# A change to a kernel

A Trainium2 kernel in raw Bass. Each change is traced through the code before it is run; then its result is given, and at the end why.

## The inputs

The reference program's inputs, by name, type and shape:

~~~text
L0_attn_x: float32 [16, 256, 128]
L0_attn_w_qkv: float32 [128, 384]
L0_attn_w_out: float32 [128, 128]
L0_attn_b_out: float32 [128]
L0_attn_proj: float32 [16, 8, 32]
L0_ffn_router_w: float32 [8, 128]
L0_ffn_router_b: float32 [8]
L0_ffn_temperature: float32 [1]
L0_ffn_wg: float32 [8, 128, 256]
L0_ffn_wp: float32 [8, 128, 256]
L0_ffn_wo: float32 [8, 256, 128]
~~~

## The kernel

This version passes the check below. Parts that the changes do not touch are left out, as marked.

~~~python
from contextlib import ExitStack
import concourse.bass as bass
from concourse import mybir
F32 = mybir.dt.float32
F32R = mybir.dt.float32r
I32 = mybir.dt.int32
ALU = mybir.AluOpType
ACT = mybir.ActivationFunctionType
AX_X = mybir.AxisListType.X
P = 128
LN_EPS = 1e-5
DEN_EPS = 1e-6
# ... lines 13 to 16 left out
def build_program(nc, x, wqT, wkT, wv, w_out, b_out, proj, router_wT, router_b, temperature, w_expert, out):
    D = wv.shape[0]
    NT = x.shape[1] // D
    NB = NT // 2
    HEADS, F = 16, proj.shape[1]
    HD = D // HEADS
    E = router_wT.shape[1]
    FF = w_expert.shape[2] // 3
# ... lines 25 to 30 left out
    TOPK = 2
    ST = 256
    SLOT_TILES = (NT * P * TOPK - E) // ST + E
    LOOP = 6
    GROUP = 4
    NG = NT // GROUP
# ... lines 37 to 39 left out
    EARLY = 14
# ... lines 41 to 44 left out
    YR = 16
    DX = D + 16
    USED = D + 2
    SPARE = SLOT_TILES * ST
    TOKENS = NT * P
    slots_x = nc.dram_tensor("slots_x", [SLOT_TILES * ST, DX], F32, kind="Internal").ap()
    rows_y = nc.dram_tensor("rows_y", [SLOT_TILES * ST + TOPK * TOKENS, D], F32, kind="Internal").ap()
    with ExitStack() as ctx:
        def sb(name, shape, dt=F32):
            return ctx.enter_context(nc.sbuf_tensor(name, shape, dt))
        def sem(name):
            return ctx.enter_context(nc.semaphore(name))
        ident = sb("ident", [P, P])
        ones = sb("ones", [P, P])
        earlier = sb("earlier", [P, P])
        earlier_r, ones_r = sb("earlier_r", [P, P], F32R), sb("ones_r", [P, P], F32R)
        head_of_row = sb("head_of_row", [P, HEADS])
        chunk_mask = sb("chunk_mask", [P, AUG])
        rank_of_expert = sb("rank_of_expert", [P, E])
        tile_number = sb("tile_number", [P, SLOT_TILES, E])
# ... lines 65 to 71 stand in the diff
        wqT_sb, wkT_sb, wv_sb, w_out_sb = (sb(n, [P, D]) for n in ("wqT_sb", "wkT_sb", "wv_sb", "w_out_sb"))
        b_out_sb = sb("b_out_sb", [P, D])
        proj_sb = sb("proj_sb", [P, F])
        proj_diag = sb("proj_diag", [P, HEADS, F])
        w_feat_high, w_feat_low = (sb(n, [P, 2, FEAT], F32R) for n in ("w_feat_high", "w_feat_low"))
        xnT_high, xnT_low = (sb(n, [P, NT * P], F32R) for n in ("xnT_high", "xnT_low"))
        router_sb = sb("router_sb", [P, E])
        router_b_sb = sb("router_b_sb", [P, E])
        temp_sb = sb("temp_sb", [P, 1])
        temp_lim = sb("temp_lim", [P, 1])
        inv_temp = sb("inv_temp", [P, 1])
        stats = sb("stats", [P, NT, 6])
        moments = sb("moments", [P, NT, 2])
        std = sb("std", [P, NT])
        rstd = sb("rstd", [P, NT])
        shift = sb("shift", [P, NT])
# ... lines 88 to 96 left out
        W = NT * E
        scores = sb("scores", [P, W])
        row_max, row_sum, row_ln = (sb(n, [P, NT]) for n in ("row_max", "row_sum", "row_ln"))
# ... lines 100 to 103 left out
        gate_sum, gate_inv, best_rank = (sb(n, [P, NT]) for n in ("gate_sum", "gate_inv", "best_rank"))
        top = [sb(f"top{k}", [P, NT]) for k in range(TOPK)]
# ... lines 106 to 108 left out
        top_sum, top_inv = sb("top_sum", [P, NT]), sb("top_inv", [P, NT])
        second_weight = sb("second_weight", [P, NT])
        prefix, start = (sb(n, [P, E, NT]) for n in ("prefix", "start"))
# ... lines 112 to 114 left out
        slot_f = [sb(f"slot_f{k}", [P, NT]) for k in range(TOPK)]
        slot_i = [sb(f"slot_i{k}", [P, NT], I32) for k in range(TOPK)]
        past = sb("past", [P, SLOT_TILES, E])
        expert_f = sb("expert_f", [P, SLOT_TILES])
        expert_i = sb("expert_i", [P, SLOT_TILES], I32)
        w_tile = sb("w_tile", [P, LOOP, 3 * FF])
        zeros = w_tile[:, 0, 0:2 * DX]
        x_tile = [sb(f"x_tile{i}", [P, 2, USED]) for i in range(LOOP)]
# ... lines 123 to 128 left out
        row_i = sb("row_i", [P, SLOT_TILES, 2], I32)
        bank = [ctx.enter_context(nc.psum_tensor(f"bank{i}", [P, 512], F32)) for i in range(8)]
        V_BANK, Z_BANK, QT_BANK, KV_BANK, ROUTE_BANK = 0, 1, 5, 6, 7
        ND = CH * AUG
        x_landed = [sem(f"x_landed{g}") for g in range(NG)]
        feature_weights_landed, weights_landed, zeros_landed = (
            sem(n) for n in ("feature_weights_landed", "weights_landed", "zeros_landed"))
        zeros_set, consts_set, ident_set, chunk_mask_set = (
            sem(n) for n in ("zeros_set", "consts_set", "ident_set", "chunk_mask_set"))
        head_set, proj_landed = sem("head_set"), sem("proj_landed")
        stats_done, moments_done, std_done, rstd_done, shift_done = (
            sem(n) for n in ("stats_done", "moments_done", "std_done", "rstd_done", "shift_done"))
        xn_by_pool, xn_by_act = sem("xn_by_pool"), sem("xn_by_act")
        xnT_ready, xnT_copied, scores_ready, base_added = (
            sem(n) for n in ("xnT_ready", "xnT_copied", "scores_ready", "base_added"))
        diag_ready, w_feat_ready, w_feat_copied = sem("diag_ready"), sem("w_feat_ready"), sem("w_feat_copied")
        w_feat_split, xnT_rounded, xnT_split = sem("w_feat_split"), sem("xnT_rounded"), sem("xnT_split")
        z_ready, z_negmax, z_shifted, feat_ready = (
            sem(n) for n in ("z_ready", "z_negmax", "z_shifted", "feat_ready"))
        v_ready, v_copied, ones_set, kv_ready, kv_masked = (
            sem(n) for n in ("v_ready", "v_copied", "ones_set", "kv_ready", "kv_masked"))
        qT_ready, qT_copied, nd_ready, den_step, att_ready = (
            sem(n) for n in ("qT_ready", "qT_copied", "nd_ready", "den_step", "att_ready"))
        attT_ready, attT_copied, proj_ready, acc_added = (
            sem(n) for n in ("attT_ready", "attT_copied", "proj_ready", "acc_added"))
        route_step = sem("route_step")
        row_shifted, row_exped, row_summed, row_lned, row_normed = (
            sem(n) for n in ("row_shifted", "row_exped", "row_summed", "row_lned", "row_normed"))
        cols_in, col_maxed, col_summed, col_lned, col_normed, rows_in = (
            sem(n) for n in ("cols_in", "col_maxed", "col_summed", "col_lned", "col_normed", "rows_in"))
        gates_summed = sem("gates_summed")
        gate_half, gate_quarter = sb("gate_half", [P, W // 2]), sb("gate_quarter", [P, W // 4])
        gates_exped, mask_ready, counts_ready, slots_ready, experts_ready = (
            sem(n) for n in ("gates_exped", "mask_ready", "counts_ready", "slots_ready", "experts_ready"))
        scattered = [sem(f"scattered{i}") for i in range(FLIGHT)]
# ... lines 164 to 169 stand in the diff
        xT_ready, up_ready, relu_done, hidden_ready, y_ready, y_copied = (
            sem(n) for n in ("xT_ready", "up_ready", "relu_done", "hidden_ready", "y_ready", "y_copied"))
        plane_landed = [[sem(f"plane{k}_landed{g}") for g in range(NG)] for k in range(TOPK)]
        added_by_pool, added_by_dve = sem("added_by_pool"), sem("added_by_dve")
        out_stored = sem("out_stored")
        N_FEATURE_WEIGHTS, N_WEIGHTS = 3, 5
        def routing_tile(j):
            return (j % 2) * NB + j // 2
        def by_tile(t):
            return t[:, :].rearrange("p (i e) -> p i e", e=E)
        def by_expert(t):
# ... lines 181 to 183 left out
        def over_tiles(t, n):
            return t[:, :].unsqueeze(1).broadcast_to([P, n, t.shape[1]])
        def xnT(j):
            return v_aug[:, j, 0:P]
        def xnT_group(g):
            return v_aug[:, g * GROUP:(g + 1) * GROUP, 0:P]
        def v_group(g):
            return v_aug[:, g * GROUP:(g + 1) * GROUP, :].rearrange("p j (c a) -> p (j c) a", a=AUG)
# ... lines 192 to 197 left out
        def late(v, n):
            return not isinstance(v, int) or v >= n
        def attend_early(engine, step, ahead_of_last=None):
            step(-1, -1, 1, back=False, tail=False, route=True)
            step(0, 0, 0, tail=False, route=True)
            for b in range(1, EARLY):
                if b == EARLY - 1 and ahead_of_last:
                    ahead_of_last()
                step(b, b // 2, b % 2)
        def attend_late(step):
            for b in range(EARLY, NB + 1):
                step(b, b // 2, b % 2, front=b + 1 < NB, back=b < NB)
        def ahead(n, q, r):
            return LOOP * q + r + n, q + (r + n) // LOOP, (r + n) % LOOP
        def y_tile(r, t):
            return xn[:, 2 * (r % YR) + t, 0:D]
        def y_plane(k, g):
            whole = (xn, w_tile)[k][:, :, :].rearrange("p j d -> p (j d)")
            return whole[:, g * GROUP * D:(g + 1) * GROUP * D]
# ... lines 217 to 220 left out
        def store_group(engine, g, added, before):
            engine.wait_ge(added, TOPK * (before + 1))
            cols = slice(g * GROUP * D, (g + 1) * GROUP * D)
            engine.dma_start(out[:, cols], acc[:, g * GROUP:(g + 1) * GROUP, :].rearrange("p j d -> p (j d)"))\
                .then_inc(out_stored, 16)
        def combine(engine, k, g, added, before):
# ... lines 227 to 229 left out
            tiles = acc[:, g * GROUP:(g + 1) * GROUP, :].rearrange("p j d -> p (j d)")
            engine.tensor_tensor(tiles, y_plane(k, g), tiles, ALU.add).then_inc(added, 1)
        def exists(k):
            return not isinstance(k, int) or k < SLOT_TILES
        def experts(engine, step):
            for k in range(LOOP):
                step(k // LOOP, k % LOOP)
            last = (SLOT_TILES - LOOP + 1) // LOOP
            with engine.Fori(1, last) as q:
                for r in range(LOOP):
                    step(q, r)
            for k in range(LOOP * last, SLOT_TILES):
                step(k // LOOP, k % LOOP)
        block = ctx.enter_context(nc.Block())
        @block.sync
        def _(sp):
            for g in range(NG):
                cols = slice(g * GROUP * D, (g + 1) * GROUP * D)
                sp.dma_start(acc[:, g * GROUP:(g + 1) * GROUP, :].rearrange("p j d -> p (j d)"),
                             x[:, cols]).then_inc(x_landed[g], 16)
            for dst, src in ((wv_sb[:, :], wv), (w_out_sb[:, :], w_out), (b_out_sb[:, :], b_out.broadcast_to([P, D])),
                             (router_b_sb[:, :], router_b.broadcast_to([P, E])),
                             (temp_sb[:, :], temperature.broadcast_to([P, 1]))):
                sp.dma_start(dst, src).then_inc(weights_landed, 16)
            sp.wait_ge(zeros_set, 1)
            ZR = ST * SLOT_TILES // P
            for r in range(0, ZR, 2):
                rows = slots_x.rearrange("(p r) d -> p (r d)", p=P)
                sp.dma_start(rows[:, r * DX:(r + 2) * DX], zeros).then_inc(zeros_landed, 16)
            expert_reg = sp.alloc_register("expert_reg")
            xs = slots_x.rearrange("(k t p) d -> k p t d", t=2, p=P)
# ... lines 261 to 266 stand in the diff
            def load_weights(k, q, r):
                sp.reg_load(expert_reg, expert_i[0:1, bass.ds(k, 1)])
                e = bass.ds(sp.snap(expert_reg, min_val=0, max_val=E - 1), 1)
                if late(k, LOOP):
                    sp.wait_ge(y_ready, k - LOOP + 1)
                sp.dma_start(w_tile[:, r, :], w_expert[e, :, :].rearrange("a p n -> (a p) n"))\
                    .then_inc(w_landed[r], 16)
            def expert_step(q, r):
                weights, rows = ahead(LOOP - 1, q, r), ahead(4, q, r)
                if exists(weights[0]) and late(weights[0], LOOP):
                    load_weights(*weights)
                if exists(rows[0]):
                    load_rows(*rows)
            sp.wait_ge(zeros_landed, 16 * (ST * SLOT_TILES // P // 2))
            sp.wait_ge(experts_ready, 1)
            for k in range(LOOP):
                load_weights(*ahead(k, 0, 0))
            for i in range(FLIGHT):
                sp.wait_ge(scattered[i], 16 * NT * TOPK // FLIGHT)
            for k in range(4):
                load_rows(*ahead(k, 0, 0))
            experts(sp, expert_step)
            for n in range(YR):
                r = (SLOT_TILES + n) % YR
                sp.wait_ge(y_sent[r], 2 * 16 * len(range(r, SLOT_TILES, YR)))
            planes = rows_y[SPARE:SPARE + TOPK * TOKENS, :].rearrange("(k p j) d -> k p (j d)", k=TOPK, p=P)
            for n in range(NG // 2):
                for g in (n, NG // 2 + n):
                    for k in range(TOPK):
                        sp.dma_start(y_plane(k, g), planes[k, :, g * GROUP * D:(g + 1) * GROUP * D])\
                            .then_inc(plane_landed[k][g], 16)
            for g in range(NG // 2):
                store_group(sp, g, added_by_pool, g)
            sp.wait_ge(out_stored, 16 * (NG + 1))
        @block.gpsimd
        def _(pool):
            def row_after(k, first, end):
                pool.iota(xn[:, first:end, D], pattern=[[1, end - first]], base=SPARE + k * TOKENS + first,
                          channel_multiplier=NT, allow_small_or_imprecise_dtypes=True).then_inc(meta_set, 1)
# ... lines 306 to 335 left out
            row_after(0, 0, NT)
            pool.iota(spare_row[:, :], pattern=[[P, 2 * SLOT_TILES]], base=0, channel_multiplier=1,
# ... lines 338 to 341 left out
            pool.iota(tile_number[:, :, :], pattern=[[ST, SLOT_TILES], [0, E]], base=0, channel_multiplier=0,
                      allow_small_or_imprecise_dtypes=True).then_inc(consts_set, 1)
            for g in range(NG):
                pool.wait_ge(rstd_done, g + 1)
                for t in range(GROUP - BY_ACT):
                    j = g * GROUP + t
                    ins = pool.tensor_scalar(xn[:, j, 0:D], acc[:, j, :], moments[:, j, 0:1], rstd[:, j:j + 1],
                                             ALU.subtract, ALU.mult)
                ins.then_inc(xn_by_pool, 1)
            for g in range(NG):
                cols = slice(g * GROUP * P, (g + 1) * GROUP * P)
                pool.wait_ge(xnT_copied, g + 1)
                pool.tensor_copy(by_token_tile(xnT_high[:, cols]), xnT_group(g)).then_inc(xnT_rounded, 1)
                pool.wait_ge(xnT_rounded, g + 1)
                pool.tensor_tensor(by_token_tile(xnT_low[:, cols]), xnT_group(g), by_token_tile(xnT_high[:, cols].bitcast(F32)),
                                   ALU.subtract)\
                    .then_inc(xnT_split, 1)
            def set_ones(g):
                pool.wait_ge(v_ready, g + 1)
                pool.wait_ge(xnT_split, g + 1)
                pool.memset(v_group(g)[:, :, VC:AUG], 1.0).then_inc(ones_set, 1)
            def half_tile(n):
                return n // 2, slice(n % 2 * D // 2, (n % 2 + 1) * D // 2)
# ... lines 365 to 373 stand in the diff
            for g in range(NG - 2):
                set_ones(g)
            pool.wait_ge(gates_exped, 1)
            parts = by_tile(gate_exp)
            for n in range(3):
                half, to = E >> (n + 1), (gate_half, gate_quarter, gate_sum)[n]
                if n >= 1:
                    pool.wait_ge(gates_summed, n)
                to = to[:, :].rearrange("p (i e) -> p i e", e=half)
                pool.tensor_tensor(to, parts[:, :, 0:half], parts[:, :, half:2 * half], ALU.add).then_inc(gates_summed, 1)
                parts = to
            pool.wait_ge(gates_summed, 3)
            pool.tensor_scalar(gate_sum[:, :], gate_sum[:, :], GATE_EPS, None, ALU.add).then_inc(gates_summed, 1)
            for g in range(NG - 2, NG):
                set_ones(g)
            pool.wait_ge(zeros_landed, 16 * (ST * SLOT_TILES // P // 2))
            pool.wait_ge(weights_set, TOPK)
            for k in range(TOPK):
                pool.wait_ge(slots_ready, k + 1)
                for j in range(NT):
                    i = routing_tile(j)
                    n = k * NT + j
                    if k == 1 and j == 0:
                        second_choice(0, SETTLED, 0)
                    if k == 1 and j == SETTLED:
                        second_choice(SETTLED, NT, 1)
                    if n >= FLIGHT:
                        pool.wait_ge(scattered[n % FLIGHT], 16 * (n // FLIGHT))
                    pool.wait_ge(z_shifted, 4 * LOOP_FROM - LEAD + 8 * n // PER_TWO)
                    pool.indirect_dma_start(slots_x, bass.IndirectOffsetOnAxis(slot_i[k][:, i:i + 1], 0),
# ... lines 404 to 422 stand in the diff
                    combine(pool, k, n, added_by_pool, n)
        CONSTS = 9
        @block.tensor
        def _(pe):
            def feature_weights():
                pe.wait_ge(diag_ready, 1)
                diag = proj_diag[:, :, :].rearrange("p h f -> p (h f)")
                pe.matmul(bank[2][:, :], wkT_sb[:, :], diag, start=True, stop=True).then_inc(w_feat_ready, 1)
                pe.matmul(bank[3][:, :], wqT_sb[:, :], diag, start=True, stop=True).then_inc(w_feat_ready, 1)
            def keep_warm(n, free_bank):
                for _ in range(n):
                    pe.matmul(bank[free_bank][:, 0:P], ones[:, :], ones[:, :], start=True, stop=True)
            def transposes(g):
# ... lines 436 to 439 left out
                for t in range(GROUP):
                    mm = pe.transpose(bank[g % 2][:, t * P:(t + 1) * P], xn[:, g * GROUP + t, 0:D], ident[:, :])
                mm.then_inc(xnT_ready, 1)
            def router(g):
                pe.wait_ge(xnT_copied, g + 1)
                for t in range(GROUP):
                    j = g * GROUP + t
# ... lines 447 to 455 left out
            for g in range(NG):
# ... lines 457 to 462 left out
            def z(n, f):
                if n == 0:
                    pe.wait_ge(xnT_split, f // 2 + 1)
                if late(f, 1):
                    pe.wait_ge(z_shifted, 4 * f + n - 3)
                to, half, qk = bank[Z_BANK + n][:, :], n % 2, n // 2
                pe.matmul(to, xT(xnT_high, f, half), w_feat_high[:, qk, :], start=True, stop=False)
                pe.matmul(to, xT(xnT_high, f, half), w_feat_low[:, qk, :], start=False, stop=False)
                pe.matmul(to, xT(xnT_low, f, half), w_feat_high[:, qk, :], start=False, stop=True).then_inc(z_ready, 1)
            def values(g):
                if g == 0:
                    pe.wait_ge(weights_landed, 16 * N_WEIGHTS)
                if g >= 2:
                    pe.wait_ge(v_copied, g - 1)
                for t in range(GROUP):
                    mm = pe.matmul(v_bank(g)[:, t * P:(t + 1) * P], xnT(g * GROUP + t), wv_sb[:, :], start=True, stop=True)
                mm.then_inc(v_ready, 1)
            def kv(b, par):
                pe.wait_ge(feat_ready, 4 * b + 2)
                pe.wait_ge(v_copied, NG - 1 if b == 0 else NG)
                pe.wait_ge(ones_set, b // 2 + 1)
                if late(b, 1):
# ... lines 485 to 490 stand in the diff
                                       v_aug[:, 2 * b + h, c * AUG:(c + 1) * AUG], start=(h == 0), stop=(h == 1))
                mm.then_inc(kv_ready, 1)
            def qT(h, b, par, route):
                pe.wait_ge(feat_ready, 4 * b + 3 + h)
                if h == 1 and route:
                    pe.wait_ge(qT_copied, 2 * b + 1)
                elif h == 1:
                    pe.wait_ge(slots_ready, TOPK)
                    pe.wait_ge(qT_copied, 2 * b)
                elif late(b, 2):
                    pe.wait_ge(acc_added, b - 1)
# ... lines 502 to 528 left out
            def route_link(n):
                part = n % 5
                if n < 0:
                    router(NG - 1)
# ... lines 533 to 549 left out
                        mm = pe.transpose(bank[ROUTE_BANK][:, W + h * P:W + (h + 1) * P],
                                          col_log[:, h * P:(h + 1) * P], ident[:, :])
                    mm.then_inc(rows_in, 1)
            def step(b, b_half, par, front=True, back=True, tail=True, route=False):
                f, f_par = b + 1, 1 - par
                link = LINKS * f if route else None
                if route and b < 0:
                    route_link(link - 1)
                if front:
                    z(0, f)
                if route and b >= 0:
# ... lines 561 to 569 stand in the diff
                    z(2, f)
                    route_link(link + 3)
                    route_link(link + 4)
                    z(3, f)
                    route_link(link + 5)
                    route_link(link + 6)
                if back:
                    if route:
                        values(NG - 2)
                        values(NG - 1)
                    kv(b, par)
                if tail:
                    attention_T(b - 1)
                if not front and back:
# ... lines 584 to 593 stand in the diff
                    keep_warm(3, Z_BANK)
                if back:
                    numden(b, par)
            pe.wait_ge(xnT_copied, NG)
            pe.wait_ge(w_feat_split, 2)
            attend_early(pe, step)
            def rows_T(k, q, r):
                pe.wait_ge(rows_landed[r], 16 * (q + 1))
                if late(k, 2):
                    pe.wait_ge(xT_low_ready, k - 1)
                for t in range(2):
                    mm = pe.transpose(bank[r % 2][:, t * P:(t + 1) * P], x_tile[r][:, t, 0:D], ident[:, :])
                mm.then_inc(xT_ready, 1)
            def up(k, q, r):
                par = r % 2
                pe.wait_ge(xT_low_ready, k + 1)
                pe.wait_ge(w_low_ready, k + 1)
                if late(k, 2):
                    pe.wait_ge(hidden_ready, k - 1)
                for half in range(2):
                    for c in range(FC):
                        cols = slice(half * FF + c * P, half * FF + (c + 1) * P)
                        to = bank[2 + 2 * half + par][:, c * ST:(c + 1) * ST]
                        pe.matmul(to, w_high[par][:, cols], xT_high[par][:, :], start=True, stop=False)
                        pe.matmul(to, w_high[par][:, cols], xT_low[par][:, :], start=False, stop=False)
                        mm = pe.matmul(to, w_low[par][:, cols], xT_high[par][:, :], start=False, stop=True)
                    mm.then_inc(up_ready, 1)
            def down(k, q, r):
# ... lines 622 to 627 stand in the diff
                        mm = pe.matmul(bank[6 + r % 2][:, t * D:(t + 1) * D], hidden[r % 2][:, c, t * P:(t + 1) * P],
                                       w_tile[:, r, at:at + D], start=(c == 0), stop=(c == FC - 1))
                mm.then_inc(y_ready, 1)
            def expert_step(q, r):
                if exists(ahead(2, q, r)[0]):
                    rows_T(*ahead(2, q, r))
                if exists(ahead(1, q, r)[0]):
                    up(*ahead(1, q, r))
                down(*ahead(0, q, r))
            pe.wait_ge(z_shifted, 4 * (EARLY + 1))
            pe.wait_ge(acc_added, EARLY - 1)
# ... lines 639 to 643 left out
            pe.wait_ge(att_ready, EARLY)
            experts(pe, expert_step)
            attend_late(step)
        @block.scalar
        def _(act):
# ... lines 649 to 653 left out
            def root(g):
                act.wait_ge(moments_done, g + 1)
                tiles = slice(g * GROUP, (g + 1) * GROUP)
                act.activation(std[:, tiles], moments[:, tiles, 1], ACT.Sqrt, bias=eps_tile[:, :])\
                    .then_inc(std_done, 1)
            def normalise(g):
                act.wait_ge(shift_done, g + 1)
                for j in range((g + 1) * GROUP - BY_ACT, (g + 1) * GROUP):
                    ins = act.activation(xn[:, j, 0:D], acc[:, j, :], ACT.Identity, bias=shift[:, j:j + 1],
                                         scale=rstd[:, j:j + 1])
                ins.then_inc(xn_by_act, 1)
# ... lines 665 to 667 left out
            for g in range(NG + 2):
                if g < NG:
                    root(g)
                if 1 <= g <= NG:
# ... lines 672 to 675 left out
            def features(n, f, par):
                act.wait_ge(z_shifted, 4 * f + n + 1)
                if late(f, 2):
# ... lines 679 to 687 left out
            def copy_qT(h, b, route):
                act.wait_ge(qT_ready, 2 * b + h + 1)
                if late(b, 1):
                    act.wait_ge(nd_ready, b)
                act.copy(qT_sb[h][:, :], bank[qT_bank(h, route)][:, :]).then_inc(qT_copied, 1)
            def copy_attT(b):
                act.wait_ge(attT_ready, b + 1)
                if late(b, 1):
# ... lines 696 to 717 left out
            def step(b, b_half, par, front=True, back=True, tail=True, route=False):
# ... lines 719 to 725 left out
                if front:
                    features(0, f, f_par)
                links(1, 2)
                if front:
# ... lines 730 to 734 left out
                if back and route:
                    copy_values(NG - 2)
                    copy_values(NG - 1)
# ... lines 738 to 743 left out
                if front and not route:
                    features(2, f, f_par)
                if front:
                    features(3, f, f_par)
            def rows_high(k, q, r):
                act.wait_ge(xT_ready, k + 1)
                if late(k, 2):
                    act.wait_ge(up_ready, 2 * k - 2)
                act.copy(xT_high[r % 2][:, :], bank[r % 2][:, 0:ST]).then_inc(xT_high_ready, 1)
            def weights_high(k, q, r):
                act.wait_ge(w_landed[r], 16 * (q + 1))
                act.copy(w_high[r % 2][:, :], w_tile[:, r, 0:2 * FF]).then_inc(w_high_ready, 1)
            def first_weights_high():
                for k in range(2):
                    weights_high(k, 0, k)
            def relu(k, q, r):
                act.wait_ge(up_ready, 2 * k + 1)
# ... lines 761 to 777 stand in the diff
            act.wait_ge(added_by_dve, TOPK * (NG // 2))
            for b in range(NB - 2, NB):
                act.wait_ge(acc_added, b + 1)
                act.dma_start(out[:, 2 * b * D:2 * (b + 1) * D], acc[:, 2 * b:2 * b + 2, :].rearrange("p j d -> p (j d)"))\
                    .then_inc(out_stored, 16)
        @block.vector
        def _(dve):
            dve.memset(chunk_mask[:, :], 0.0).then_inc(chunk_mask_set, 1)
            dve.wait_ge(chunk_mask_set, 1)
            for m in range(HC):
                rows = slice(F * m, F * (m + 1))
                dve.memset(chunk_mask[rows, HD * m:HD * (m + 1)], 1.0).then_inc(chunk_mask_set, 1)
                dve.memset(chunk_mask[rows, VC + m:VC + m + 1], 1.0).then_inc(chunk_mask_set, 1)
            def statistics(g):
                dve.wait_ge(x_landed[g], 16)
                for t in range(GROUP):
                    ins = dve.bn_stats(stats[:, g * GROUP + t, :], acc[:, g * GROUP + t, :])
                ins.then_inc(stats_done, 1)
                dve.wait_ge(stats_done, g + 1)
                for t in range(GROUP):
                    ins = dve.bn_aggr(moments[:, g * GROUP + t, :], stats[:, g * GROUP + t, :])
                ins.then_inc(moments_done, 1)
            def scale_and_shift(g):
                tiles = slice(g * GROUP, (g + 1) * GROUP)
                dve.wait_ge(std_done, g + 1)
                dve.reciprocal(rstd[:, tiles], std[:, tiles]).then_inc(rstd_done, 1)
                dve.wait_ge(rstd_done, g + 1)
                dve.scalar_tensor_tensor(shift[:, tiles], moments[:, tiles, 0], -1.0, rstd[:, tiles],
                                         ALU.mult, ALU.mult).then_inc(shift_done, 1)
            dve.wait_ge(proj_landed, 16)
            dve.wait_ge(head_set, 3)
            dve.tensor_tensor(proj_diag[:, :, :], over_tiles(proj_sb, HEADS), wide(head_of_row, F), ALU.mult)\
                .then_inc(diag_ready, 1)
            for g in range(NG + 1):
                if g < NG:
# ... lines 813 to 828 left out
            def z_shift(n, f):
                dve.wait_ge(z_negmax, 4 * f + n + 1)
                if late(f, 1):
                    dve.wait_ge(feat_ready, 4 * f + n - 3)
                dve.tensor_tensor(z_sb[n][:, :].rearrange("p (h f) -> p h f", f=F), args(n), wide(neg_max[n], F),
                                  ALU.add).then_inc(z_shifted, 1)
            def mask_kv(b, par):
                dve.wait_ge(kv_ready, b + 1)
                if late(b, 2):
                    dve.wait_ge(nd_ready, b - 1)
                dve.tensor_tensor(kv_sb[par][:, :, :], bank[KV_BANK][:, 0:CH * AUG].rearrange("p (c a) -> p c a", c=CH),
                                  over_tiles(chunk_mask, CH), ALU.mult).then_inc(kv_masked, 1)
            nd = bank[KV_BANK][:, ND:ND + 2 * CH * AUG].rearrange("p (c a) -> p c a", a=AUG)
            def denominators(b):
                dve.wait_ge(nd_ready, b + 1)
                dve.tensor_scalar(den[:, :, :], nd[:, :, VC:AUG], DEN_EPS, None, ALU.add).then_inc(den_step, 1)
            def invert(b):
                dve.wait_ge(den_step, 2 * b + 1)
                dve.reciprocal(inv_den[:, :, :], den[:, :, :]).then_inc(den_step, 1)
            def divide(b):
                dve.wait_ge(den_step, 2 * b + 2)
                if late(b, 1):
                    dve.wait_ge(attT_ready, b)
                dve.tensor_tensor(att[:, :].rearrange("p (c m d) -> p c m d", c=2 * CH, m=HC),
                                  nd[:, :, 0:VC].rearrange("p c (m d) -> p c m d", m=HC),
                                  inv_den[:, :, :].unsqueeze(3).broadcast_to([P, 2 * CH, HC, HD]), ALU.mult)\
                    .then_inc(att_ready, 1)
# ... lines 856 to 863 stand in the diff
            own = [0]
            def settle(ins):
                own[0] += 1
                ins.then_inc(route_step, 1)
                dve.wait_ge(route_step, own[0])
            def choose(k, values):
                settle(dve.tensor_reduce(top[k][:, :], by_tile(values), AX_X, ALU.max))
                settle(dve.tensor_tensor(by_tile(is_best), by_tile(values), wide(top[k], E), ALU.is_equal))
                settle(dve.tensor_tensor(by_tile(ranked), by_tile(is_best), over_tiles(rank_of_expert, NT), ALU.mult))
                settle(dve.tensor_reduce(best_rank[:, :], by_tile(ranked), AX_X, ALU.max))
                settle(dve.tensor_tensor(by_tile(chosen[k]), by_tile(ranked), wide(best_rank, E), ALU.is_equal))
            def route_link(n):
                it, part = n // 5, n % 5
                if n < 5 * SINKHORN_ITERS:
                    if part == 0:
                        if it == 0:
                            dve.wait_ge(scores_ready, NG)
                            settle(dve.scalar_tensor_tensor(
                                by_tile(scores), bank[ROUTE_BANK][:, 0:W].rearrange("p (i e) -> p i e", e=E),
                                inv_temp[:, :], over_tiles(router_b_sb, NT), ALU.mult, ALU.add))
# ... lines 884 to 891 left out
                    elif part == 1:
                        dve.wait_ge(row_exped, it + 1)
                        dve.tensor_reduce(row_sum[:, :], by_tile(row_exp), AX_X, ALU.add).then_inc(row_summed, 1)
# ... lines 895 to 902 left out
                    elif part == 4:
                        dve.wait_ge(col_lned, it + 1)
                        dve.tensor_scalar(col_log[:, :], bank[ROUTE_BANK][:, 0:W], col_negmax[:, :], col_ln[:, :],
                                          ALU.add, ALU.subtract).then_inc(col_normed, 1)
# ... lines 907 to 909 left out
                elif n == 5 * SINKHORN_ITERS + 1:
                    settle(dve.scalar_tensor_tensor(rest[:, :], chosen[0][:, :], -4.0, gate_exp[:, :], ALU.mult, ALU.add))
                    choose(1, rest)
                    dve.tensor_tensor(by_expert(mask), by_tile(chosen[0]), by_tile(chosen[1]), ALU.add).then_inc(mask_ready, 1)
# ... lines 914 to 916 left out
            def share():
                dve.wait_ge(gates_summed, 4)
                settle(dve.reciprocal(gate_inv[:, :], gate_sum[:, :]))
                for k in range(TOPK):
                    settle(dve.tensor_tensor(top[k][:, :], top[k][:, :], gate_inv[:, :], ALU.mult))
                settle(dve.scalar_tensor_tensor(top_sum[:, :], top[0][:, :], GATE_EPS, top[1][:, :], ALU.add, ALU.add))
                settle(dve.reciprocal(top_inv[:, :], top_sum[:, :]))
                dve.wait_ge(meta_set, 1)
                dve.tensor_tensor(in_token_order(xn, D + 1), in_routing_order(top[0]), in_routing_order(top_inv), ALU.mult)\
                    .then_inc(weights_set, 1)
                dve.tensor_tensor(second_weight[:, :], top[1][:, :], top_inv[:, :], ALU.mult).then_inc(weights_set, 1)
            def place():
                dve.wait_ge(counts_ready, 1)
                totals = by_expert(bank[ROUTE_BANK][:, W:2 * W])
                settle(dve.tensor_tensor_scan(prefix[:, :, :].rearrange("p e i -> p (e i)"), bank[ROUTE_BANK][:, W - 1:2 * W - 1],
                                              scan_keep[:, :, :].rearrange("p e i -> p (e i)"), 0.0, ALU.add, ALU.mult))
                settle(dve.scalar_tensor_tensor(padded_i[:, :], prefix[:, :, NT - 1], float(ST - 1), totals[:, NT - 1, :],
                                                ALU.add, ALU.add))
                settle(dve.tensor_scalar(whole_i[:, :], padded_i[:, :], -ST, None, ALU.bitwise_and))
                settle(dve.tensor_tensor_scan(end_slot[:, :], ones[:, 0:E], whole_i[:, :], 0.0, ALU.mult, ALU.add))
                settle(dve.tensor_tensor(first_slot[:, :], end_slot[:, :], whole_i[:, :], ALU.subtract))
                settle(dve.tensor_tensor(start[:, :, :], prefix[:, :, :], wide(first_slot, NT), ALU.add))
                settle(dve.tensor_tensor(by_tile(position), by_expert(bank[ROUTE_BANK][:, 0:W]),
                                         start[:, :, :].rearrange("p e i -> p i e"), ALU.add))
                for k in range(TOPK):
                    settle(dve.tensor_tensor(picked[k][:, :], chosen[k][:, :], position[:, :], ALU.mult))
                    settle(dve.tensor_reduce(slot_f[k][:, :], by_tile(picked[k]), AX_X, ALU.add))
                    dve.tensor_copy(slot_i[k][:, :], slot_f[k][:, :]).then_inc(slots_ready, 1)
                settle(dve.tensor_tensor(past[:, :, :], tile_number[:, :, :], over_tiles(end_slot, SLOT_TILES), ALU.is_ge))
                settle(dve.tensor_reduce(expert_f[:, :], past[:, :, :], AX_X, ALU.add))
                dve.tensor_scalar(expert_i[:, :], expert_f[:, :], float(E - 1), None, ALU.min).then_inc(experts_ready, 1)
            def step(b, b_half, par, front=True, back=True, tail=True, route=False):
                f = b + 1
                link = LINKS * f if route else None
                divides = tail and not (isinstance(b, int) and b == EARLY)
# ... lines 952 to 957 left out
                if front:
# ... lines 959 to 961 left out
                if front and not route:
                    z_max(1, f)
                if front:
# ... lines 965 to 969 left out
                if front:
# ... lines 971 to 975 left out
                if front:
# ... lines 977 to 979 left out
                if front:
# ... lines 981 to 983 left out
                if front:
# ... lines 985 to 995 left out
                if front and not route:
# ... lines 997 to 1001 left out
            settle(dve.reciprocal(inv_temp[:, :], temp_lim[:, :]))
            settle(dve.tensor_scalar(router_b_sb[:, :], router_b_sb[:, :], inv_temp[:, :], None, ALU.mult))
            def rows_low(k, q, r):
                dve.wait_ge(xT_high_ready, k + 1)
                dve.tensor_tensor(xT_low[r % 2][:, :], bank[r % 2][:, 0:ST], xT_high[r % 2][:, :].bitcast(F32),
                                  ALU.subtract).then_inc(xT_low_ready, 1)
            def multiply(k, q, r):
                dve.wait_ge(relu_done, k + 1)
                dve.wait_ge(up_ready, 2 * k + 2)
                if late(k, 2):
                    dve.wait_ge(y_ready, k - 1)
                dve.tensor_tensor(hidden[r % 2][:, :, :].rearrange("p c s -> p (c s)"), bank[4 + r % 2][:, :],
                                  gate_act[r % 2][:, :], ALU.mult).then_inc(hidden_ready, 1)
            def copy_y(k, q, r):
                dve.wait_ge(y_ready, k + 1)
# ... lines 1017 to 1026 stand in the diff
                    dve.wait_ge(up_ready, 2 * k - 2)
                dve.tensor_tensor(w_low[r % 2][:, :], w_tile[:, r, 0:2 * FF], w_high[r % 2][:, :].bitcast(F32),
                                  ALU.subtract).then_inc(w_low_ready, 1)
            def first_weights_low():
                for k in range(2):
                    weights_low(k, 0, k)
            def expert_step(q, r):
                if exists(ahead(2, q, r)[0]):
                    rows_low(*ahead(2, q, r))
                    weights_low(*ahead(2, q, r))
                if exists(ahead(1, q, r)[0]):
                    multiply(*ahead(1, q, r))
                copy_y(*ahead(0, q, r))
            attend_early(dve, step, first_weights_low)
            denominators(EARLY - 1)
            invert(EARLY - 1)
            divide(EARLY - 1)
            for k in range(2):
                rows_low(k, 0, k)
            multiply(0, 0, 0)
            dve.wait_ge(base_added, 2 * NT)
            for k in range(SLOT_TILES):
                expert_step(k // LOOP, k % LOOP)
            def combine_group(n):
                dve.wait_ge(acc_added, GROUP // 2 * (NG // 2 + n + 1))
                for k in range(TOPK):
# ... lines 1053 to 1058 stand in the diff
            divide(NB - 1)
            combine_group(1)
            combine_group(2)
            dve.wait_ge(acc_added, NB - 1)
            for k in range(TOPK):
                combine(dve, k, NG - 1, added_by_dve, NG // 2 - 1)
            dve.wait_ge(added_by_dve, TOPK * (NG // 2))
            add_projection(NB - 1)
def kernel(L0_attn_x, L0_attn_w_qkv, L0_attn_w_out, L0_attn_b_out, L0_attn_proj, L0_ffn_router_w, L0_ffn_router_b,
           L0_ffn_temperature, L0_ffn_wg, L0_ffn_wp, L0_ffn_wo):
    import numpy as np
# ... lines 1070 to 1072 left out
    B, T, D = x.shape
    NT = B * T // P
    w_qkv = np.asarray(L0_attn_w_qkv)
    wg, wp, wo = (np.asarray(a) for a in (L0_ffn_wg, L0_ffn_wp, L0_ffn_wo))
    E, _, FF = wg.shape
    wo_rows = wo.reshape(E, FF // P, P, D).transpose(0, 2, 1, 3).reshape(E, P, FF // P * D)
    arrays = {
        "x_dram": x.reshape(NT, P, D).transpose(1, 0, 2).reshape(P, NT * D),
# ... lines 1081 to 1094 left out
    out = nc.dram_tensor("out_dram", (P, NT * D), F32, kind="ExternalOutput").ap()
# ... lines 1096 to 1098 left out
    return got.reshape(P, NT, D).transpose(1, 0, 2).reshape(B, T, D)
~~~

## The check

Each version is built for the chip and then run in the instruction-level simulator with its race detector on. The run must end, and the outputs must be finite and agree with the reference within bounds. A version can fail by a data race, a semaphore race, a deadlock, NaN or inf, wrong values, a read of memory that it has not written, or a refusal by the build. The simulator fills memory that was never written with NaN and refuses most reads of bytes that still belong to an earlier tile.

## Change 1, to the kernel above

~~~diff
--- before.py
+++ after.py
@@ -65,7 +65,7 @@
         scan_keep = sb("scan_keep", [P, E, NT])
         spare_row = sb("spare_row", [P, 2 * SLOT_TILES])
         eps_tile = sb("eps_tile", [P, 1])
-        gap = sb("gap", [P, 2 * SLOT_TILES])
+        gap = sb("gap", [P, SLOT_TILES])
         acc = sb("acc", [P, NT, D])
         xn = sb("xn", [P, NT, DX])
         v_aug = sb("v_aug", [P, NT, CH * AUG])
@@ -164,6 +164,7 @@
         w_landed = [sem(f"w_landed{i}") for i in range(LOOP)]
         rows_landed = [sem(f"rows_landed{i}") for i in range(LOOP)]
         y_sent = [sem(f"y_sent{i}") for i in range(YR)]
+        y_by_act = sem("y_by_act")
         meta_set, weights_set, bias_added = sem("meta_set"), sem("weights_set"), sem("bias_added")
         w_high_ready, w_low_ready, xT_high_ready, xT_low_ready = (
             sem(n) for n in ("w_high_ready", "w_low_ready", "xT_high_ready", "xT_low_ready"))
@@ -261,6 +262,7 @@
             def load_rows(k, q, r):
                 if late(k, LOOP):
                     sp.wait_ge(y_copied, k - LOOP + 1)
+                    sp.wait_ge(y_by_act, k - LOOP + 1)
                 sp.dma_start(x_tile[r][:, :, :],
                              xs[bass.ds(k, 1), :, :, 0:USED].rearrange("a p t d -> (a p) t d"))\
                     .then_inc(rows_landed[r], 16)
@@ -365,9 +367,9 @@
             def add_xn(n):
                 j, cols = half_tile(n)
                 pool.tensor_tensor(acc[:, j, cols], acc[:, j, cols], xn[:, j, cols], ALU.add).then_inc(base_added, 1)
-            def add_bias(g):
-                tiles = acc[:, g * GROUP:(g + 1) * GROUP, :]
-                pool.tensor_tensor(tiles, tiles, over_tiles(b_out_sb, GROUP), ALU.add).then_inc(bias_added, 1)
+            def add_bias(n):
+                j, cols = half_tile((n + 4 * (EARLY - 1)) % (2 * NT))
+                pool.tensor_tensor(acc[:, j, cols], acc[:, j, cols], b_out_sb[:, cols], ALU.add).then_inc(bias_added, 1)
             pool.wait_ge(weights_landed, 16 * N_WEIGHTS)
             pool.wait_ge(xn_by_pool, NG)
             pool.wait_ge(xn_by_act, NG)
@@ -404,19 +406,19 @@
                                             xn[:, j, :], None).then_inc(scattered[n % FLIGHT], 16)
                     add_xn(n)
             def send_rows(k):
-                pool.wait_ge(y_copied, k + 1)
                 for t in range(2):
+                    pool.wait_ge((y_copied, y_by_act)[t], k + 1)
                     pool.indirect_dma_start(rows_y, bass.IndirectOffsetOnAxis(row_i[:, k, t:t + 1], 0), y_tile(k, t), None)\
                         .then_inc(y_sent[k % YR], 16)
-                    pool.memset(gap[:, 2 * k + t:2 * k + t + 1], 0.0)
+                    n = 2 * k + t
+                    for piece in range(n * NT // SLOT_TILES, (n + 1) * NT // SLOT_TILES):
+                        add_bias(piece)
+                pool.memset(gap[:, k:k + 1], 0.0)
             pool.wait_ge(base_added, 2 * NT)
-            for g in range(NG):
-                pool.wait_ge(acc_added, min(GROUP // 2 * (g + 1), EARLY - 1))
-                add_bias(g)
             pool.wait_ge(acc_added, EARLY - 1)
             for k in range(SLOT_TILES):
                 send_rows(k)
-            pool.wait_ge(bias_added, NG)
+            pool.wait_ge(bias_added, 2 * NT)
             pool.wait_ge(acc_added, GROUP // 2 * (NG // 2))
             for n in range(NG // 2):
                 for k in range(TOPK):
@@ -485,6 +487,7 @@
                     pe.wait_ge(att_ready, b)
                 if isinstance(b, int) and b == EARLY:
                     pe.wait_ge(y_copied, SLOT_TILES)
+                    pe.wait_ge(y_by_act, SLOT_TILES)
                 for c in range(CH):
                     for h in range(2):
                         mm = pe.matmul(bank[KV_BANK][:, c * AUG:(c + 1) * AUG], feat[par][h][:, c * P:(c + 1) * P],
@@ -561,9 +564,6 @@
                     route_link(link - 1)
                 if front:
                     z(1, f)
-                if front and not route:
-                    z(2, f)
-                    z(3, f)
                 if route:
                     for n in range(3):
                         route_link(link + n)
@@ -584,10 +584,14 @@
                     keep_warm(3, ROUTE_BANK)
                 if back:
                     qT(0, b, par, route)
+                if front and not route:
+                    z(2, f)
                 if back:
                     qT(1, b, par, route)
                 if route and back:
                     route_link(link + LINKS)
+                if front and not route:
+                    z(3, f)
                 if tail:
                     project(b - 1, last=not back, route=route)
                 if not front and back:
@@ -622,6 +626,7 @@
                 pe.wait_ge(hidden_ready, k + 1)
                 if late(k, 2):
                     pe.wait_ge(y_copied, k - 1)
+                    pe.wait_ge(y_by_act, k - 1)
                 for t in range(2):
                     for c in range(FC):
                         at = 2 * FF + c * D
@@ -761,17 +766,24 @@
                 if late(k, 2):
                     act.wait_ge(hidden_ready, k - 1)
                 act.activation(gate_act[r % 2][:, :], bank[2 + r % 2][:, :], ACT.Relu).then_inc(relu_done, 1)
+            def copy_y(k, q, r):
+                act.wait_ge(y_ready, k + 1)
+                if late(k, YR):
+                    act.wait_ge(y_sent[k % YR], 2 * 16 * (k // YR))
+                act.mul(y_tile(k, 1), bank[6 + r % 2][:, D:2 * D], x_tile[r][:, 1, D + 1:D + 2]).then_inc(y_by_act, 1)
             def expert_step(q, r):
                 if exists(ahead(2, q, r)[0]):
                     rows_high(*ahead(2, q, r))
                     weights_high(*ahead(2, q, r))
                 if exists(ahead(1, q, r)[0]):
                     relu(*ahead(1, q, r))
+                copy_y(*ahead(0, q, r))
             attend_early(act, step, first_weights_high)
             for k in range(2):
                 rows_high(k, 0, k)
             relu(0, 0, 0)
-            experts(act, expert_step)
+            for k in range(SLOT_TILES):
+                expert_step(k // LOOP, k % LOOP)
             attend_late(step)
             for n in range(NG // 2 - 1):
                 store_group(act, NG // 2 + n, added_by_dve, n)
@@ -856,8 +868,8 @@
             def add_projection(b):
                 dve.wait_ge(proj_ready, b + 1)
                 dve.wait_ge(base_added, 4 * b + 4)
-                if b == EARLY - 1:
-                    dve.wait_ge(bias_added, NG)
+                if late(b, EARLY - 1):
+                    dve.wait_ge(bias_added, 2 * NT - 4 * (EARLY - 1))
                 tiles = acc[:, bass.ds(2 * b, 2), :]
                 dve.tensor_tensor(tiles, bank[QT_BANK][:, 0:2 * P].rearrange("p (t d) -> p t d", t=2), tiles, ALU.add)\
                     .then_inc(acc_added, 1)
@@ -1017,10 +1029,8 @@
                 if late(k, YR):
                     dve.wait_ge(y_sent[k % YR], 2 * 16 * (k // YR))
                 dve.tensor_tensor(row_i[:, k, :], x_tile[r][:, :, D], spare_row[:, 2 * k:2 * k + 2], ALU.max)
-                for t in range(2):
-                    ins = dve.tensor_scalar(y_tile(k, t), bank[6 + r % 2][:, t * D:(t + 1) * D],
-                                            x_tile[r][:, t, D + 1:D + 2], None, ALU.mult)
-                ins.then_inc(y_copied, 1)
+                dve.tensor_scalar(y_tile(k, 0), bank[6 + r % 2][:, 0:D], x_tile[r][:, 0, D + 1:D + 2], None, ALU.mult)\
+                    .then_inc(y_copied, 1)
             def weights_low(k, q, r):
                 dve.wait_ge(w_high_ready, k + 1)
                 if late(k, 2):
@@ -1053,6 +1063,7 @@
                     combine(dve, k, NG // 2 + n, added_by_dve, n)
             for b in range(EARLY, NB):
                 step(b, b // 2, b % 2, front=b + 1 < NB)
+            dve.wait_ge(bias_added, 2 * NT)
             combine_group(0)
             denominators(NB - 1)
             invert(NB - 1)
~~~

### Trace

1. Diff by hunk.
- `gap` becomes `[P, SLOT_TILES]`.
- Semaphore `y_by_act` is added.
- SP `load_rows` also waits on `y_by_act`.
- `add_bias` works on half tiles of `acc`.
- `send_rows` waits per `t`, runs bias pieces, and does one memset. The final wait is `bias_added >= 2 * NT`.
- PE `kv` at `EARLY` also waits on `y_by_act`.
- PE `z(2)` and `z(3)` move behind `qT(0)` and `qT(1)`.
- PE `down` waits on `y_by_act`.
- ACT gains `copy_y` (bank 6/7 columns D:2D, `x_tile[r]`, `xn`), and its expert loop is unrolled.
- DVE `add_projection` waits on another `bias_added` count.
- DVE `copy_y` keeps only t = 0.
- DVE waits for all bias before `combine_group(0)`.

2. Sizes. Three halvings of E down to 1 give E = 8. Bank 7 holds `0:2*W` in 512 columns, and W = 256 with NT = 32 fits that and `EARLY = 14`. Then NB = 16, NG = 8 and SLOT_TILES = 8184 // 256 + 8 = 39. D = P = 128 by the transposes. `gap[:, k:k + 1]` ends at 39, inside its new shape.

3. Does the bias loop cover each half tile once? For n = 0, `range(0, 0)` is empty. For n = 1, `range(0, 1)` gives piece 0. For n = 77, 77*32//39 = 63 and 78*32//39 = 64, so it gives piece 63. There are 64 pieces, which matches `2 * NT`. Piece 0 goes to half tile 52 and piece 11 to 63. Piece 12 wraps to 0, and piece 63 goes to 51.

4. Do the bias writes meet a projection write on `acc`? `pool.wait_ge(acc_added, EARLY - 1)` is 13, so projections 0..12, half tiles 0..51, are complete before any piece. Pieces 0..11 cover 52..63, the tiles of b = 13, 14 and 15. `add_projection` for b >= 13 waits for 64 - 52 = 12. Only Pool increments `bias_added`, in its queue order, so 12 means exactly those pieces. Later pieces touch tiles 0..25, which projections 13..15 do not. The `add_xn` writes are ahead of `base_added` 64, which Pool waits on. Each piece keeps its partitions, so the Skill page on GPSIMD cores gives no hazard between cores here.

5. Combination. Pool waits for `bias_added` 64 and `acc_added` 8 before groups 0..3, tiles 0..15. DVE waits for 64 before `combine_group(0)`, and groups 4..7 follow. Stores wait on the added counts. This part is ordered. No cycle arises, since Pool needs only `y_copied`, `y_by_act` and 13 early projections to finish the pieces.

6. May ACT write `xn` too early? `y_tile(0, 1)` is `xn[:, 1, 0:D]`. DVE has `dve.wait_ge(base_added, 2 * NT)`, but `multiply(0, 0, 0)` stands before it, so `y_ready` 1 can precede base 64. The last Pool reads of tile 1 by `add_xn` are n = 2 and 3. PE waits `acc_added` 13 before the experts, and `add_projection(12)` waited `base_added` 52, so these two are done. The scatter reads of tile 1 are done too: SP waits on every `scattered[i]` before rows land. ACT at k = 1 needs `hidden_ready` 2, which lies behind the DVE wait for 64. The suspicion closes.

7. Reuse of the y ring. At k = 16 ACT waits `y_sent[0] >= 32`, both sends of k = 0. At k = 38 it waits `y_sent[6] >= 64`, the sends of 6 and 22. Pool waits `y_copied` for t = 0 and `y_by_act` for t = 1. `row_i` is written on DVE ahead of the instruction that increments `y_copied`, and Pool waits for that before both sends.

8. Reuse of `x_tile` and banks. `load_rows(6)` waits for 1 on both semaphores, which covers the DVE and ACT reads of slot 0. `down(2)` waits for 1 on both before writing bank 6. `kv(14)` waits for 39 on both, and the `qT` uses of bank 7 follow it on PE. ACT's operands are an fp32 PSUM input, a `[P,1]` SBUF scale and an SBUF output. The same engine already takes an AP scale in `normalise`.

9. Does a cycle appear in the expert loop? `down(k)` needs `y_by_act` k-1, that is ACT `copy_y(k-2)`. ACT reaches it after `rows_high(k)`, `weights_high(k)` and `relu(k-1)`. PE issues `rows_T(k)` and `up(k-1)` in its step k-2, before `down(k)`. SP `load_rows(k+4)` needs `y_by_act` k-1, already behind. Nothing here closes a loop.

10. Does moving z form one? For b = 13, f = 14, PE now runs z(0), z(1), kv(13), attention_T(12), qT(0), z(2), qT(1), z(3), project(12). `z(3)` waits `z_shifted` 4f = 56, counts of earlier features. `qT(1)` waits `qT_copied` 26 and `feat_ready` 56, also earlier. `attention_T` needs the division of b-1. If DVE divided only after maximum 2 of f, both would stop. The DVE order at lines 952 to 983 is left out, so the printed lines neither show that nor exclude it. `project` stays behind z(3), so `add_projection` keeps its relation.

11. Do the two y copies touch one PSUM bank together? DVE waits `y_ready` k+1 and reads `bank[6 + r % 2][:, 0:D]`. ACT waits `y_ready` k+1 and reads `bank[6 + r % 2][:, D:2 * D]`. At k = 0 both read bank 6 on all 128 partitions, at k = 1 bank 7, at k = 38 (r = 2) bank 6. Neither waits on the other's semaphore: `y_by_act` is awaited by SP, Pool and PE, and `y_copied` likewise. DVE may be held at k = 0 by `base_added`, and ACT by relu, but that is timing. Disjoint columns do not help: the Trainium skill's PSUM page measures ScalarE read with VectorE read in one bank and quadrant as a collision, disjoint columns included. The earlier kernel had DVE do both halves, so this pairing is new.

12. Other bank pairs. `rows_low` still waits for `xT_high_ready`, which keeps ACT and DVE apart on banks 0 and 1. `multiply` waits for `relu_done`. These show bank sharing ordered by semaphores everywhere else in the expert loop, unlike the new pair.

13. Weighing. Bias pieces, y ring, bank reuse and waits close. The DVE order for z(2) stays unseen. The unordered reads of bank 6/7 by ACT and DVE start at the first expert tiles and recur 39 times. The forecast is a PSUM bank conflict, with the reservation that both accesses are reads of disjoint columns, which a detector that looks only for writes would let through.

Verdict before the run: it fails with a data race (chance of passing: 45 in 100).

### Result

The version failed with a data race.

~~~text
PsumBankConflict: PSUM bank conflict (core 0): Activation READ(bank6) and the earlier DVE READ(bank6) both use PSUM bank 6, partitions 0-31, and nothing orders them: the earlier instruction is DVE instruction #350 and engine Activation is only synchronized with DVE instructions through #345.
Prior Instruction I-4739 : DVE TensorScalarPtr out=[dt.float32@xn_set:[[4608, 128], [1, 128]]] in=[dt.float32@bank6_set:[[512, 128], [1, 128]], dt.float32@x_tile0_set+129:[[260, 128], [1, 1]]] op0=AluOpType.mult reverse0=False op1=AluOpType.bypass reverse1=False apply_transpose=False is_tensor_scalar_addr=False is_scalar_tensor_tensor=False is_tensor_tensor_scan=False negate_second_output=False  update:S[y_copied]++1
Current Instruction I-3560 : ACT Activation wait:S[y_ready]>=1 out=[dt.float32@xn_set+144:[[4608, 128], [1, 128]]] in=[dt.float32@bank6_set+128:[[512, 128], [1, 128]], 0, dt.float32@x_tile0_set+259:[[260, 128], [1, 1]], 0] func=ActivationFunctionType.Identity  update:S[y_by_act]++1
~~~

## Trying a fix

Step 11 found it: DVE #350, the t = 0 copy incrementing `y_copied`, reads bank 6; ACT I-3560 waits only `y_ready` 1, which leaves ACT synchronized through #345. ACT must wait for `y_copied` k+1; the one line orders both banks at every k.

~~~diff
--- before.py
+++ after.py
@@ -769,4 +769,5 @@
             def copy_y(k, q, r):
                 act.wait_ge(y_ready, k + 1)
+                act.wait_ge(y_copied, k + 1)
                 if late(k, YR):
                     act.wait_ge(y_sent[k % YR], 2 * 16 * (k // YR))
~~~

ACT's read of bank 6 or 7 now follows DVE's, and `down(k+2)` already waits for both. The new risk is a cycle: DVE `copy_y(k)` needs `rows_high(k+2)`, `weights_high(k+2)` and `relu(k+1)`, all ahead of ACT's wait, and at k >= 16 only sends of k-16. None closes. The late attention steps, partly left out, could still hide a second fault after the experts, which lowers the chance somewhat. Chance of passing: 87 in 100.

The patched version passed the check.

The run confirms that `act.wait_ge(y_copied, k + 1)` orders the two reads and that no cycle or second fault follows in the simulator; the patched version was not run on a chip. The patch cures the fault. It gives up the overlap of the two halves of one tile: ACT still copies t = 1, but only behind DVE's copy. The late attention steps, which the forecast left open, passed as well.

## Why change 1 failed

The deciding rule is on the Trainium skill's PSUM page: two engines must be ordered per bank and quadrant, even read against read and at disjoint columns. In the passing kernel DVE alone read both halves, so its queue kept them on one engine. A chip would be exposed to harm when the reads overlap: the page measured `PSUM_COLLISION` on 20 of 20 executes for overlapping ScalarE and VectorE reads, with mostly wrong data. This kernel on a chip: not run.

The trace in hindsight. The forecast was right, and step 11 decided it. Step 12 is false in part: it counts `multiply` waiting for `relu_done` as ordered bank sharing, but `relu` reads `bank[2 + r % 2]` and `multiply` reads `bank[4 + r % 2]`, so that pair shares no bank. The verdict does not rest on it. The recounted numbers hold: 8184 // 256 + 8 = 39, pieces 0 to 63, 64 - 52 = 12, `y_sent[6]` at 64 for k = 38, `z_shifted` 56. The stride 4608 = 32 * 144 in the message confirms NT = 32, which step 2 had inferred. The "`qT` uses of bank 7" in step 8 rest on the unprinted `qT_bank`. The result settles the doubt in step 13: the checker does object to two reads of disjoint columns. Step 10 left open whether moving z(2) and z(3) closes a cycle with left-out DVE lines. The patched version keeps that move and its run ended, so no such cycle arose.

To carry over. When a PSUM drain is split between ScalarE and VectorE, check that the two halves lie in different banks, or in different 32-partition quadrants of one bank, or that a semaphore orders the two reads. Disjoint columns and a shared wait on the producer are not enough.
